# A change to a kernel

A Trainium2 kernel in raw Bass. Each change is traced through the code before it is run; then its result is given, and at the end why.

## The inputs

The reference program's inputs, by name, type and shape:

~~~text
x: float32 [4096, 256]
adj: float32 [4096, 4096]
L0_gnn_W: float32 [4, 64, 64]
L0_gnn_V: float32 [4, 2, 64, 1]
L0_gnn_enc_bn_gamma: float32 [256]
L0_gnn_enc_bn_beta: float32 [256]
L0_gnn_enc_mlp_W: float32 [256, 256]
L0_gnn_enc_mlp_b: float32 [256]
L0_gnn_enc_mlp_bn_gamma: float32 [256]
L0_gnn_enc_mlp_bn_beta: float32 [256]
L0_gnn_dec_mlp_W: float32 [256, 256]
L0_gnn_dec_mlp_b: float32 [256]
L0_gnn_dec_mlp_bn_gamma: float32 [256]
L0_gnn_dec_mlp_bn_beta: float32 [256]
~~~

## The kernel

This version passes the check below. Parts that the changes do not touch are left out, as marked.

~~~python
from contextlib import ExitStack
import concourse.bass as bass
from concourse import mybir
ALU = mybir.AluOpType
ACT = mybir.ActivationFunctionType
F32 = mybir.dt.float32
F16 = mybir.dt.float16
F8 = mybir.dt.float8e4
ds = bass.ds
P = 128
N = 4096
F = 256
H = 4
D = F // H
NT = N // P
NB = F // P
HP = 2
CH = 2048
NCH = N // CH
BK = 512
NC = N // BK
PASSES = NCH * NB
RING = 4
ITS = NT // RING
EPS_BN = 1e-6
EPS_LN = 1e-5
EPS_NORM = 1e-12
TINY = 1e-30
LO_SCALE = 2048.0
GI = 512
NG = N // GI
GT = GI // P
def build(nc, xT, x, adjT, W, WT, V, enc_g, enc_b, encm_WT, encm_bias, encm_g, encm_b,
          decm_WT, decm_bias, decm_g, decm_b, out):
    adj8 = nc.dram_tensor("adj8", [N, N // 4], F32, kind="Internal").ap()
    f1_d = nc.dram_tensor("f1_d", [H, N], F32, kind="Internal").ap()
    den_d = nc.dram_tensor("den_d", [H, N], F32, kind="Internal").ap()
    rec_d = nc.dram_tensor("rec_d", [H, N], F32, kind="Internal").ap()
    with ExitStack() as ctx:
        def sb(name, shape, dt=F32):
            return ctx.enter_context(nc.sbuf_tensor(name, shape, dt))
        def sem(name):
            return ctx.enter_context(nc.semaphore(name))
        vals = sb("vals", [P, NT, F])
        agg = sb("agg", [P, NB, N])
        ering = sb("ering", [P, RING, HP * CH])
        f1b = sb("f1b", [P, 2, HP, CH])
        io = sb("io", [P, 8192])
        vx = sb("vx", [P, RING, HP, D + 1])
        wm = sb("wm", [P, NB, P + 2 * H])
        wtbd = sb("wtbd", [P, NB, P])
        vbd = sb("vbd", [P, NB, 2 * H])
        wenc = sb("wenc", [P, NB, F])
        wdec = sb("wdec", [P, NB, F])
        cols = sb("cols", [P, NB, 8])
        f2h = sb("f2h", [P, NT, H])
# ... lines 57 to 63 left out
        bnc = sb("bnc", [P, 3, NB, 4])
# ... lines 65 to 68 left out
        ps = ctx.enter_context(nc.psum_tensor("ps", [P, 8, BK], F32))
        mask_w = io[:, 0:RING * CH // 4].rearrange("p (s n) -> p s n", s=RING)
        mask = io[:, 0:RING * CH // 4].bitcast(F8).rearrange("p (s n) -> p s n", s=RING)
        stage = io[:, 2048:6144].rearrange("p (s n) -> p s n", s=2)
        rden = io[:, 6144:8192]
        adjg_w = io[:, :].rearrange("p (s t n) -> p s t n", s=2, t=NT)
        adjg = io[:, :].bitcast(F8).rearrange("p (s t n) -> p s t n", s=2, t=NT)
        xTs = ering[:, 2:4, :]
        f1row = agg[0:H, 0, :]
        tmp_enc = io[:, 2048:6144].rearrange("p (a k n) -> p a k n", a=2, n=BK)
        tmp_dec = f1b[:, :, :, :].rearrange("p a h (k n) -> p a (h k) n", n=BK)
# ... lines 80 to 83 left out
        utmp = f1b[:, 1, :, :].rearrange("p h (k f) -> p (h k) f", f=F)
        ybuf = agg[:, 0, :].rearrange("p (k f) -> p k f", f=F)
        s = {k: sem(k) for k in (
            "zeroed", "w_in", "mlp_in", "cols_in", "ident_set", "ones_set",
            "wv_done", "wv_copied", "xw_full", "xw_free", "f1_full", "f1_copied", "f1_stored",
            "tanh_done", "e_ready", "p_ready", "e_used", "vx_ready", "mask_conv",
            "evacuated", "den_stored", "den_in", "rec_made", "rec_stored", "rden_in", "agg_done",
            "stats_done", "scaled", "bn_mv", "bn_sd", "bn_step", "xn_ready", "z_full", "z_free", "elu_step", "y_step0",
            "h_ready", "y_full", "y_free", "yc_ready", "tr_full", "tr_copied", "emb_ready",
            "xn_in", "sum_ready", "ln_aggr", "ln_sd", "ln_rec", "x1_done", "hi_made",
            "d_made", "lo_made", "u_full", "u_free", "lo_scaled", "deg_step", "deg_sqrt", "y_step",
            "y_sqrt", "y_ready", "fin_step", "held")}
        x_in = [sem(f"x_in{k}") for k in range(4)]
        f1_in = [sem(f"f1_in{b}") for b in range(2)]
        mask_in = [sem(f"mask_in{k}") for k in range(RING)]
        stage_in = [sem(f"stage_in{k}") for k in range(2)]
# ... lines 100 to 102 left out
        def first_visit(p):
            return p in (0, NB)
        def visit(p):
            return sum(first_visit(q) for q in range(p))
        def reload(p):
            return p - visit(p)
        def chunk(p):
            return (p % PASSES) // NB
        def pair(p):
            return p % NB
        def tile_of(it, u):
            return it * RING + u
        def evacuations(p):
            return 4 * (p + 1) if p < PASSES else 4 * PASSES + 2 * (p + 1 - PASSES)
        def very_first(p, it):
            return p == 0 and isinstance(it, int) and it == 0
        def held(eng):
            eng.sem_inc(s["held"], 1)
        block = ctx.enter_context(nc.Block())
        @block.sync
        def _(sp):
# ... lines 124 to 138 left out
            def store_f1(c):
                sp.wait_ge(s["f1_copied"], (c + 1) * NC // NCH)
                sp.dma_start(f1_d[:, c * CH:(c + 1) * CH], f1row[:, c * CH:(c + 1) * CH])\
                    .then_inc(s["f1_stored"], 16)
                sp.wait_ge(s["f1_stored"], 16 * (c + 1))
            def load_f1(p):
                for h in range(HP):
                    src = f1_d[pair(p) * HP + h:pair(p) * HP + h + 1, chunk(p) * CH:(chunk(p) + 1) * CH]
                    sp.dma_start(f1b[:, p % 2, h, :], src.to_broadcast([P, CH])).then_inc(f1_in[p % 2], 16)
# ... lines 148 to 150 left out
            def bring_adj(p, it):
# ... lines 152 to 160 left out
                store_adj8(p, tile_of(it, RING - 1), RING - 1)
            def store_adj8(p, n, slot):
                sp.wait_ge(s["mask_conv"], visit(p) * NT + n + 1)
                sp.dma_start(adj8[ds(n * P, P), chunk(p) * CH // 4:(chunk(p) + 1) * CH // 4], mask_w[:, slot, :])\
                    .then_inc(adj_stored[slot], 16)
            def load_masks(p, it):
                for u in range(RING):
                    n = tile_of(it, u)
                    sp.wait_ge(s["p_ready"], NT * p + n - RING + 1)
                    sp.dma_start(mask_w[:, u, :], adj8[ds(n * P, P), chunk(p) * CH // 4:(chunk(p) + 1) * CH // 4])\
                        .then_inc(mask_in[u], 16)
            def spread_den(p):
                sp.wait_ge(s["evacuated"], evacuations(p))
                for h in range(HP):
                    sp.dma_start(den_d[pair(p) * HP + h:pair(p) * HP + h + 1, chunk(p) * CH:(chunk(p) + 1) * CH],
                                 rden[D * h:D * h + 1, :]).then_inc(s["den_stored"], 16)
                sp.wait_ge(s["den_stored"], 32 * (p + 1))
                for h in range(HP):
                    src = den_d[pair(p) * HP + h, chunk(p) * CH:(chunk(p) + 1) * CH]
                    sp.dma_start(dsm[D * h:D * h + D, :], src.rearrange("(q c) -> q c", c=32))\
                        .then_inc(s["den_in"], 16)
            def spread_rec(p):
                sp.wait_ge(s["rec_made"], 2 * (p + 1))
                for h in range(HP):
                    dst = rec_d[pair(p) * HP + h, chunk(p) * CH:(chunk(p) + 1) * CH]
                    sp.dma_start(dst.rearrange("(q c) -> q c", c=32), rsm[D * h:D * h + D, :])\
                        .then_inc(s["rec_stored"], 16)
                sp.wait_ge(s["rec_stored"], 32 * (p + 1))
                load_rec(p)
            def load_rec(p):
                for h in range(HP):
                    src = rec_d[pair(p) * HP + h:pair(p) * HP + h + 1, chunk(p) * CH:(chunk(p) + 1) * CH]
                    sp.dma_start(rden[D * h:D * h + D, :], src.to_broadcast([D, CH])).then_inc(s["rden_in"], 16)
            for p in range(2 * PASSES):
                tiles = bring_adj if first_visit(p) else load_masks
                if p == 1:
                    for k in range(RING):
                        sp.wait_ge(adj_stored[k], 16 * ITS)
                if p == NB + 1:
                    for k in range(RING):
                        sp.wait_ge(adj_stored[k], 32 * ITS)
                tiles(p, 0)
                if p == 0:
                    store_f1(1)
                if 1 <= p <= PASSES:
                    spread_den(p - 1)
                if p == PASSES:
                    spread_rec(p - 1)
                if p > PASSES:
                    sp.wait_ge(s["agg_done"], p - 1)
                    load_rec(p - 1)
                tiles(p, 1)
                if 1 <= p < PASSES:
                    spread_rec(p - 1)
                if 1 <= p and p + 1 < 2 * PASSES:
                    sp.wait_ge(s["tanh_done"], NT * p)
                    load_f1(p + 1)
                with sp.Fori(2, ITS) as it:
                    tiles(p, it)
            sp.wait_ge(s["agg_done"], 2 * PASSES - 1)
            load_rec(2 * PASSES - 1)
            sp.wait_ge(s["e_used"], 2 * PASSES * NT)
            sp.dma_start(xn, x.rearrange("(t p) f -> p t f", p=P)).then_inc(s["xn_in"], 16)
            sp.wait_ge(s["agg_done"], 2 * PASSES)
            adj_v = adj8.rearrange("(t p) n -> p t n", p=P)
            def load_group(g, slot):
                sp.dma_start(adjg_w[:, slot, :, :], adj_v[:, :, ds(g * (GI // 4), GI // 4)]).then_inc(adjg_in[slot], 16)
            def store_group(g):
                for k in range(GT):
                    sp.wait_ge(s["y_ready"], GT * g + k + 1)
                    sp.dma_start(out[ds(g * GI + k * P, P), :], ybuf[:, k, :]).then_inc(out_free[k], 16)
# ... lines 232 to 243 left out
        def _(pool):
# ... lines 245 to 256 left out
            def steps(p, it):
                for u in range(RING):
                    n = tile_of(it, u)
                    m = NT * p + n
                    if not very_first(p, it):
                        pool.wait_ge(s["e_used"], m - RING + 1)
                    pool.tensor_copy(vx[:, u, :, 0:D],
                                     vals[:, ds(n, 1), pair(p) * P:(pair(p) + 1) * P]
                                     .rearrange("p a (h d) -> p (a h) d", h=HP)).then_inc(s["vx_ready"], 1)
            for p in range(2 * PASSES):
                if p == 0:
                    pool.wait_ge(s["xw_free"], NT)
                if p == PASSES:
                    pool.wait_ge(s["tr_copied"], NT // 2)
                steps(p, 0)
                with pool.Fori(1, ITS) as it:
                    steps(p, it)
        @block.scalar
        def _(act):
            def tanh(p, it, u):
                n = tile_of(it, u)
                m = NT * p + n
                if not very_first(p, it):
                    act.wait_ge(s["e_used"], m - RING + 1)
                elif u < 2:
                    act.wait_ge(s["xw_free"], n + 1)
                else:
                    act.wait_ge(s["xw_free"], NT)
                    act.wait_ge(s["f1_copied"], NC)
                for h in range(HP):
                    k = pair(p) * HP + h
                    last = act.activation(ering[:, u, h * CH:(h + 1) * CH], f1b[:, p % 2, h, :], ACT.Tanh,
                                          bias=f2h[:, ds(n, 1), k],
                                          scale=0.5)
                last.then_inc(s["tanh_done"], 1)
            def exp(p, n, slot):
                act.wait_ge(s["tanh_done"], NT * p + n + 1)
                act.activation(ering[:, slot, :], ering[:, slot, :], ACT.Exp, scale=0.5)\
                    .then_inc(s["e_ready"], 1)
            def steps(p, it):
                for u in range(RING):
                    tanh(p, it, u)
                    if not (very_first(p % PASSES, it) and u == 0):
                        exp(p, tile_of(it, u) - 1, (u - 1) % RING)
            def elu_parts(k, v, full, free, room, bank, tmp, slot, bias):
                act.wait_ge(s[full], k + 1)
                if not (isinstance(k, int) and k < 4):
                    act.wait_ge(s[room], k - 3)
                b = cols[:, v % 2, bias:bias + 1] if bias is not None else 0.0
                act.activation(tmp[:, 0, slot + v, :], ps[:, bank + v, :], ACT.Exp, bias=b)
                act.activation(tmp[:, 1, slot + v, :], ps[:, bank + v, :], ACT.Relu, bias=b).then_inc(s[free], 1)
            def bn_sqrt(k):
                act.wait_ge(s["bn_mv"], k + 1)
                act.activation(bnc[:, k, :, 0], mv[:, :, 1], ACT.Sqrt, bias=eps[:, 0:1]).then_inc(s["bn_sd"], 1)
            def encoder():
                def copy_transposed(c, v):
                    for q in range(2):
                        act.wait_ge(s["tr_full"], 2 * c + q + 1)
                        act.activation(vals[:, ds(4 * c + 2 * q, 2), :].rearrange("p a f -> p (a f)"),
                                       ps[:, 4 + 2 * v + q, :], ACT.Copy).then_inc(s["tr_copied"], 1)
                def piece(c, v):
                    for o in range(NB):
                        elu_parts(2 * c + o, 2 * v + o, "z_full", "z_free", "h_ready", 0, tmp_enc, 0, 2)
                for c in range(2):
                    piece(c, c)
                with act.Fori(1, NC // 2) as i:
                    for v in range(2):
                        piece(2 * i + v, v)
                        copy_transposed(2 * i + v - 2, v)
                for c in range(NC - 2, NC):
                    copy_transposed(c, c % 2)
            def decoder():
                def y_piece(c, v):
                    for o in range(NB):
                        elu_parts(2 * c + o, 2 * v + o, "y_full", "y_free", "yc_ready", 4, tmp_dec, 4, None)
                def z_piece(c, v):
                    for o in range(NB):
                        elu_parts(2 * NC + 2 * c + o, 2 * v + o, "z_full", "z_free", "h_ready", 0, tmp_dec, 0, 5)
                y_piece(0, 0)
                for c in range(2):
                    y_piece(c + 1, (c + 1) % 2)
                    z_piece(c, c)
                with act.Fori(1, NC // 2 - 1) as i:
                    for v in range(2):
                        y_piece(2 * i + v + 1, (v + 1) % 2)
                        z_piece(2 * i + v, v)
                y_piece(NC - 1, 1)
                z_piece(NC - 2, 0)
                z_piece(NC - 1, 1)
# ... lines 346 to 350 left out
            def ln_sqrt(g):
                act.wait_ge(s["ln_aggr"], 8 * (g + 1))
                act.activation(lnsd[:, 8 * g:8 * g + 8, 0], lnmv[:, 8 * g:8 * g + 8, 1], ACT.Sqrt,
                               bias=eps[:, 1:2]).then_inc(s["ln_sd"], 1)
            def hi(g):
                act.wait_ge(s["x1_done"], 8 * (g + 1))
                act.activation(x1s[:, 8 * g:8 * g + 8, 0:F], vals[:, 8 * g:8 * g + 8, :], ACT.Copy)\
                    .then_inc(s["hi_made"], 1)
            def lo(g):
                act.wait_ge(s["d_made"], g + 1)
                act.activation(x1s[:, 8 * g:8 * g + 8, F:2 * F], dtmp[:, 8 * (g % 2):8 * (g % 2) + 8, :],
                               ACT.Copy, scale=LO_SCALE).then_inc(s["lo_made"], 1)
            act.wait_ge(s["ones_set"], 4)
            for p in range(2 * PASSES):
                if p == PASSES:
                    exp(p - 1, NT - 1, RING - 1)
                act.wait_ge(f1_in[p % 2], 32 * (p // 2 + 1))
                steps(p, 0)
                if p == PASSES:
                    act.wait_ge(s["cols_in"], 16 * 8)
                    bn_sqrt(0)
                    encoder()
                    bn_sqrt(1)
                with act.Fori(1, ITS) as it:
                    steps(p, it)
            exp(2 * PASSES - 1, NT - 1, RING - 1)
            decoder()
            bn_sqrt(2)
            act.wait_ge(s["bn_step"], 4 * 3)
            for c in range(4):
                affine_out(c)
# ... lines 382 to 397 left out
            with act.Fori(0, NG) as g:
                for k in range(GT):
                    act.wait_ge(s["u_full"], GT * g + k + 1)
                    act.activation(utmp[:, k, :], ps[:, k, F:2 * F], ACT.Copy, scale=1.0 / LO_SCALE)\
                        .then_inc(s["lo_scaled"], 1)
                    act.activation(degs[:, k, 0:1], ps[:, 4 + k, 0:1], ACT.Sqrt).then_inc(s["deg_sqrt"], 1)
                    act.wait_ge(s["y_step"], 3 * (GT * g + k) + 3)
                    act.activation(degs[:, k, 7:8], lnmv[:, k, 1:2], ACT.Sqrt, bias=eps[:, 1:2])\
                        .then_inc(s["y_sqrt"], 1)
        @block.vector
        def _(dve):
# ... lines 409 to 411 left out
            def f1_rows(c):
                for u in range(4):
                    dve.wait_ge(s["f1_full"], 4 * c + u + 1)
                    dve.tensor_copy(agg[0:H, 0, (4 * c + u) * BK:(4 * c + u + 1) * BK], ps[0:H, u, :])\
                        .then_inc(s["f1_copied"], 1)
            f1_rows(0)
            with dve.Fori(0, ITS) as it:
                for u in range(RING):
# ... lines 420 to 423 left out
                    for b in range(NB):
                        last = dve.tensor_scalar(f2h[:, ds(n, 1), b * HP:(b + 1) * HP],
                                                 bank[:, b:b + 1, P + H + b * HP:P + H + (b + 1) * HP],
                                                 0.5, None, ALU.mult)
                    last.then_inc(s["xw_free"], 1)
            f1_rows(1)
            def masks(p, it, us=range(RING)):
                for u in us:
                    n = tile_of(it, u)
                    if first_visit(p):
                        dve.wait_ge(stage_in[u % 2], 16 * (visit(p) * NT // 2 + it * 2 + u // 2 + 1))
                        if not very_first(p, it):
                            dve.wait_ge(adj_stored[u], 16 * (visit(p) * ITS + it))
                        held(dve)
                        dve.tensor_copy(mask[:, u, :], stage[:, u % 2, :], saturate=False)\
                            .then_inc(s["mask_conv"], 1)
                        dve.wait_ge(s["mask_conv"], visit(p) * NT + n + 1)
                    else:
                        dve.wait_ge(mask_in[u], 16 * (reload(p) * ITS + it + 1))
                    dve.wait_ge(s["e_ready"], NT * p + n + 1)
                    held(dve)
                    e = ering[:, u, :].rearrange("p (h n) -> p h n", h=HP)
                    dve.tensor_tensor(e, e, mask[:, u:u + 1, :].to_broadcast([P, HP, CH]), ALU.mult)\
                        .then_inc(s["p_ready"], 1)
            def evacuate(p):
                dve.wait_ge(s["e_used"], NT * (p + 1))
                for h in range(HP):
                    rows = slice(D * h, D * h + D)
                    src = ps[0:D, 4 * h:4 * h + 4, :]
                    dve.tensor_copy(agg[rows, pair(p), chunk(p) * CH:(chunk(p) + 1) * CH]
                                    .rearrange("p (k n) -> p k n", k=4), src).then_inc(s["evacuated"], 1)
                    if p < PASSES:
                        dve.tensor_copy(rden[D * h:D * h + 1, :].rearrange("p (k n) -> p k n", k=4),
                                        ps[D:D + 1, 4 * h:4 * h + 4, :]).then_inc(s["evacuated"], 1)
            def reciprocals(p):
                dve.wait_ge(s["den_in"], 32 * (p + 1))
                dve.tensor_scalar(dsm[:, :], dsm[:, :], TINY, None, ALU.max).then_inc(s["rec_made"], 1)
                dve.wait_ge(s["rec_made"], 2 * p + 1)
                dve.reciprocal(rsm[:, :], dsm[:, :]).then_inc(s["rec_made"], 1)
            def normalise(p):
# ... lines 464 to 466 left out
                if p < PASSES:
                    dve.tensor_tensor(a, a, rden[:, :], ALU.mult).then_inc(s["agg_done"], 1)
                    dve.wait_ge(s["agg_done"], p + 1)
                    for k in range(4):
                        c = chunk(p) * 4 + k
                        last = dve.bn_stats(stats[:, pair(p), c, :], agg[:, pair(p), c * BK:(c + 1) * BK])
                    return last
                dve.tensor_tensor(a, a, rden[:, :], ALU.mult).then_inc(s["scaled"], 1)
                dve.wait_ge(s["scaled"], p - PASSES + 1)
                dve.tensor_scalar(a, a, bnc[:, 1, pair(p), 1:2], bnc[:, 1, pair(p), 3:4], ALU.mult, ALU.add)\
                    .then_inc(s["agg_done"], 1)
            step = [0]
            def link(ins):
                step[0] += 1
                ins.then_inc(s["bn_step"], 1)
                dve.wait_ge(s["bn_step"], step[0])
            def bn_coefficients(k, gamma, beta):
                for b in range(NB):
                    last = dve.bn_aggr(mv[:, b, :], stats[:, b, :, :].rearrange("p c s -> p (c s)"))
                last.then_inc(s["bn_mv"], 1)
                dve.wait_ge(s["bn_mv"], k + 1)
                dve.wait_ge(s["bn_sd"], k + 1)
                c = bnc[:, k, :, :]
                link(dve.reciprocal(c[:, :, 1], c[:, :, 0]))
                link(dve.tensor_tensor(c[:, :, 1], c[:, :, 1], cols[:, :, gamma], ALU.mult))
                link(dve.tensor_tensor(c[:, :, 2], mv[:, :, 0], c[:, :, 1], ALU.mult))
                link(dve.tensor_tensor(c[:, :, 3], cols[:, :, beta], c[:, :, 2], ALU.subtract))
# ... lines 494 to 516 left out
            def encoder():
                bn_coefficients(0, 0, 1)
                for cc in (slice(0, BK), slice(BK, N)):
                    for b in range(NB):
                        dve.tensor_scalar(agg[:, b, cc], agg[:, b, cc], bnc[:, 0, b, 1:2], bnc[:, 0, b, 3:4],
                                          ALU.mult, ALU.add).then_inc(s["xn_ready"], 1)
                dve.wait_ge(s["xn_ready"], 2 * NB)
                with dve.Fori(0, NC // 2) as i:
                    for v in range(2):
                        h_piece(0, 2 * i + v, v, tmp_enc, agg, agg)
                dve.wait_ge(s["h_ready"], 2 * NC)
                bn_coefficients(1, 3, 4)
            for p in range(2 * PASSES):
                if p == PASSES:
                    evacuate(p - 1)
                    masks(p, 0, (0, 1))
                    reciprocals(p - 1)
                    masks(p, 0, (2,))
                    normalise(p - 1).then_inc(s["stats_done"], 1)
                    dve.wait_ge(s["stats_done"], 1)
                    dve.wait_ge(s["cols_in"], 16 * 8)
                    encoder()
                    masks(p, 0, (3,))
                elif p:
                    masks(p, 0, (0,))
                    evacuate(p - 1)
# ... lines 543 to 565 left out
            def sums(g):
# ... lines 567 to 569 left out
                        last = dve.bn_stats(lnst[:, t, :], vals[:, t, :])
                    return last
                for j in range(4 * g, 4 * g + 4):
                    dve.wait_ge(s["tr_full"], 2 * NC + j + 1)
                    dve.tensor_tensor(vals[:, 2 * j:2 * j + 2, :].rearrange("p a f -> p (a f)"), ps[:, j % 8, :],
                                      xn[:, 2 * j:2 * j + 2, :].rearrange("p a f -> p (a f)"), ALU.add)\
                        .then_inc(s["sum_ready"], 1)
# ... lines 577 to 650 left out
        def _(pe):
# ... lines 652 to 657 left out
            def f1_rows(c):
                if c >= 4:
                    pe.wait_ge(s["f1_copied"], c - 3)
                if c % 2 == 0:
                    pe.wait_ge(x_in[c // 2], 16)
                for b in range(NB):
                    last = pe.matmul(ps[0:H, c % 4, :], wm[:, b, P:P + H], xTs[:, b, c * BK:(c + 1) * BK],
                                     start=(b == 0), stop=(b == NB - 1))
                last.then_inc(s["f1_full"], 1)
# ... lines 667 to 681 left out
            def steps(p, it):
                for u in range(RING):
                    n = tile_of(it, u)
                    m = NT * p + n
                    fixed = isinstance(it, int)
                    start, stop = fixed and it == 0 and u == 0, fixed and it == ITS - 1 and u == RING - 1
                    pe.wait_ge(s["vx_ready"], m + 1)
                    pe.wait_ge(s["p_ready"], m + 1)
                    for h in range(HP):
                        if start and p % PASSES:
                            before = evacuations(p - 1) - evacuations(p - 2) if p > 1 else 4
                            pe.wait_ge(s["evacuated"], evacuations(p - 1) - (HP - 1 - h) * before // HP)
                        for c in range(4):
                            last = pe.matmul(ps[0:D + 1, 4 * h + c, :], vx[:, u, h, :],
                                             ering[:, u, h * CH + c * BK:h * CH + (c + 1) * BK],
                                             start=start, stop=stop)
                    last.then_inc(s["e_used"], 1)
            def z_chunk(w, src, c, base):
                for o in range(NB):
                    k = base + 2 * c + o
                    if k >= 4:
                        pe.wait_ge(s["z_free"], k - 3)
                    for b in range(NB):
                        last = pe.matmul(ps[:, k % 4, :], w[:, b, o * P:(o + 1) * P],
                                         src[:, b, c * BK:(c + 1) * BK], start=(b == 0), stop=(b == NB - 1))
                    last.then_inc(s["z_full"], 1)
            def transposes(c, bank):
                for q in range(2):
                    for t in range(2):
                        for b in range(NB):
                            n = 4 * c + 2 * q + t
                            last = pe.transpose(ps[:, bank + q, t * F + b * P:t * F + (b + 1) * P],
                                                agg[:, b, n * P:(n + 1) * P], ident[:, :])
                    last.then_inc(s["tr_full"], 1)
            for p in range(2 * PASSES):
                if p == PASSES:
                    pe.wait_ge(s["mlp_in"], 32)
                    pe.wait_ge(s["ident_set"], 2)
                    pe.wait_ge(s["evacuated"], evacuations(p - 1))
                    for c in range(NC + 2):
                        if c < NC:
                            pe.wait_ge(s["xn_ready"], NB if c == 0 else 2 * NB)
                            z_chunk(wenc, agg, c, 0)
                        if c >= 2:
                            pe.wait_ge(s["h_ready"], 2 * (c - 1))
                            if c >= 4:
                                pe.wait_ge(s["tr_copied"], 2 * (c - 3))
                            transposes(c - 2, 4 + 2 * (c % 2))
                    pe.wait_ge(s["tr_copied"], 2 * NC)
                steps(p, 0)
                with pe.Fori(1, ITS - 1) as it:
# ... lines 733 to 771 left out
def kernel(x, adj, L0_gnn_W, L0_gnn_V, L0_gnn_enc_bn_gamma, L0_gnn_enc_bn_beta, L0_gnn_enc_mlp_W,
# ... lines 773 to 788 left out
    for name, a in host.items():
        a = np.ascontiguousarray(a)
        arrays[f"in_{name}"] = a
        args.append(nc.dram_tensor(f"in_{name}", a.shape, mybir.dt.from_np(a.dtype), kind="ExternalInput").ap())
    out = nc.dram_tensor("out", [N, F], F32, kind="ExternalOutput").ap()
# ... lines 794 to 797 left out
~~~

## The check

Each version is built for the chip and then run in the instruction-level simulator with its race detector on. The run must end, and the outputs must be finite and agree with the reference within bounds. A version can fail by a data race, a semaphore race, a deadlock, NaN or inf, wrong values, a read of memory that it has not written, or a refusal by the build. The simulator fills memory that was never written with NaN and refuses most reads of bytes that still belong to an earlier tile.

## Change 1, to the kernel above

~~~diff
--- before.py
+++ after.py
@@ -26,7 +26,10 @@
 EPS_LN = 1e-5
 EPS_NORM = 1e-12
 TINY = 1e-30
-LO_SCALE = 2048.0
+SCALE = 2048.0
+STORED = 3
+SPLIT = 1
+MADE = RING - 1
 GI = 512
 NG = N // GI
 GT = GI // P
@@ -34,6 +37,7 @@
           decm_WT, decm_bias, decm_g, decm_b, out):
     adj8 = nc.dram_tensor("adj8", [N, N // 4], F32, kind="Internal").ap()
     f1_d = nc.dram_tensor("f1_d", [H, N], F32, kind="Internal").ap()
+    e_d = nc.dram_tensor("e_d", [PASSES * ITS * P, 2 * HP * CH], F16, kind="Internal").ap()
     den_d = nc.dram_tensor("den_d", [H, N], F32, kind="Internal").ap()
     rec_d = nc.dram_tensor("rec_d", [H, N], F32, kind="Internal").ap()
     with ExitStack() as ctx:
@@ -46,7 +50,8 @@
         ering = sb("ering", [P, RING, HP * CH])
         f1b = sb("f1b", [P, 2, HP, CH])
         io = sb("io", [P, 8192])
-        vx = sb("vx", [P, RING, HP, D + 1])
+        vx = sb("vx", [P, RING, HP, P])
+        vd = sb("vd", [P, P])
         wm = sb("wm", [P, NB, P + 2 * H])
         wtbd = sb("wtbd", [P, NB, P])
         vbd = sb("vbd", [P, NB, 2 * H])
@@ -73,6 +78,9 @@
         rden = io[:, 6144:8192]
         adjg_w = io[:, :].rearrange("p (s t n) -> p s t n", s=2, t=NT)
         adjg = io[:, :].bitcast(F8).rearrange("p (s t n) -> p s t n", s=2, t=NT)
+        ering16 = ering[:, :, :].bitcast(F16)
+        split16 = io[:, 2048:6144].bitcast(F16)
+        vx16 = vx[:, :, :, :].rearrange("p s h m -> p s (h m)").bitcast(F16)
         xTs = ering[:, 2:4, :]
         f1row = agg[0:H, 0, :]
         tmp_enc = io[:, 2048:6144].rearrange("p (a k n) -> p a k n", a=2, n=BK)
@@ -88,11 +96,13 @@
             "wv_done", "wv_copied", "xw_full", "xw_free", "f1_full", "f1_copied", "f1_stored",
             "tanh_done", "e_ready", "p_ready", "e_used", "vx_ready", "mask_conv",
             "evacuated", "den_stored", "den_in", "rec_made", "rec_stored", "rden_in", "agg_done",
-            "stats_done", "scaled", "bn_mv", "bn_sd", "bn_step", "xn_ready", "z_full", "z_free", "elu_step", "y_step0",
+            "stats_done", "split_step", "e_split", "e_stored", "split_done", "vx_zero", "v_step",
+            "em_ready", "u_step", "bn_mv", "bn_sd", "bn_step", "xn_ready", "z_full", "z_free", "elu_step", "y_step0",
             "h_ready", "y_full", "y_free", "yc_ready", "tr_full", "tr_copied", "emb_ready",
             "xn_in", "sum_ready", "ln_aggr", "ln_sd", "ln_rec", "x1_done", "hi_made",
             "d_made", "lo_made", "u_full", "u_free", "lo_scaled", "deg_step", "deg_sqrt", "y_step",
             "y_sqrt", "y_ready", "fin_step", "held")}
+        e_loaded = sem("e_loaded")
         x_in = [sem(f"x_in{k}") for k in range(4)]
         f1_in = [sem(f"f1_in{b}") for b in range(2)]
         mask_in = [sem(f"mask_in{k}") for k in range(RING)]
@@ -112,6 +122,20 @@
             return p % NB
         def tile_of(it, u):
             return it * RING + u
+        def made(p, it, u):
+            if p < PASSES:
+                return NT * p + tile_of(it, u) + 1
+            return NT * PASSES + MADE * (ITS * (p - PASSES) + it) + u + 1
+        def made_before(p, it, u):
+            if p == PASSES and isinstance(it, int) and it == 0:
+                return NT * p - RING + u + 1
+            return made(p, it, u) - (RING if p < PASSES else MADE)
+        def computed(p, u):
+            return p < PASSES or u != STORED
+        def hi_lo(p):
+            if p < PASSES - 1:
+                return agg[:, 0, CH:N].bitcast(F16), agg[:, 1, CH:N].bitcast(F16)
+            return stage[:, 0, :].bitcast(F16), stage[:, 1, :].bitcast(F16)
         def evacuations(p):
             return 4 * (p + 1) if p < PASSES else 4 * PASSES + 2 * (p + 1 - PASSES)
         def very_first(p, it):
@@ -165,10 +189,31 @@
                     .then_inc(adj_stored[slot], 16)
             def load_masks(p, it):
                 for u in range(RING):
-                    n = tile_of(it, u)
-                    sp.wait_ge(s["p_ready"], NT * p + n - RING + 1)
-                    sp.dma_start(mask_w[:, u, :], adj8[ds(n * P, P), chunk(p) * CH // 4:(chunk(p) + 1) * CH // 4])\
-                        .then_inc(mask_in[u], 16)
+                    if computed(p, u):
+                        n = tile_of(it, u)
+                        sp.wait_ge(s["p_ready"], made_before(p, it, u))
+                        sp.dma_start(mask_w[:, u, :], adj8[ds(n * P, P), chunk(p) * CH // 4:(chunk(p) + 1) * CH // 4])\
+                            .then_inc(mask_in[u], 16)
+            def store_e(p, it):
+                sp.wait_ge(s["e_split"], ITS * p + it + 1)
+                for a in range(2):
+                    sp.dma_start(e_d[ds((ITS * p + it) * P, P), a * HP * CH:(a + 1) * HP * CH], hi_lo(p)[a])\
+                        .then_inc(s["e_stored"], 16)
+            def load_e(p, it):
+                sp.wait_ge(s["e_used"], NT * p + RING * it + STORED - RING + 1)
+                sp.dma_start(ering16[:, STORED, :], e_d[ds((ITS * (p - PASSES) + it) * P, P), :])\
+                    .then_inc(e_loaded, 16)
+            def after_tiles(p, it):
+                fixed = isinstance(it, int) and it == 0
+                if p < PASSES and fixed and p > 0:
+                    store_e(p - 1, ITS - 1)
+                elif p < PASSES and not fixed:
+                    store_e(p, it - 1)
+                if p == PASSES and fixed:
+                    store_e(p - 1, ITS - 1)
+                    sp.wait_ge(s["e_stored"], 32 * PASSES * ITS)
+                if p >= PASSES:
+                    load_e(p, it)
             def spread_den(p):
                 sp.wait_ge(s["evacuated"], evacuations(p))
                 for h in range(HP):
@@ -200,6 +245,7 @@
                     for k in range(RING):
                         sp.wait_ge(adj_stored[k], 32 * ITS)
                 tiles(p, 0)
+                after_tiles(p, 0)
                 if p == 0:
                     store_f1(1)
                 if 1 <= p <= PASSES:
@@ -210,13 +256,15 @@
                     sp.wait_ge(s["agg_done"], p - 1)
                     load_rec(p - 1)
                 tiles(p, 1)
+                after_tiles(p, 1)
                 if 1 <= p < PASSES:
                     spread_rec(p - 1)
                 if 1 <= p and p + 1 < 2 * PASSES:
-                    sp.wait_ge(s["tanh_done"], NT * p)
+                    sp.wait_ge(s["tanh_done"], made(p - 1, ITS - 1, RING - 1 if p <= PASSES else MADE - 1))
                     load_f1(p + 1)
                 with sp.Fori(2, ITS) as it:
                     tiles(p, it)
+                    after_tiles(p, it)
             sp.wait_ge(s["agg_done"], 2 * PASSES - 1)
             load_rec(2 * PASSES - 1)
             sp.wait_ge(s["e_used"], 2 * PASSES * NT)
@@ -260,13 +308,34 @@
                     m = NT * p + n
                     if not very_first(p, it):
                         pool.wait_ge(s["e_used"], m - RING + 1)
-                    pool.tensor_copy(vx[:, u, :, 0:D],
-                                     vals[:, ds(n, 1), pair(p) * P:(pair(p) + 1) * P]
-                                     .rearrange("p a (h d) -> p (a h) d", h=HP)).then_inc(s["vx_ready"], 1)
+                    v = vals[:, ds(n, 1), pair(p) * P:(pair(p) + 1) * P].rearrange("p a c -> p (a c)")
+                    if p < PASSES:
+                        pool.tensor_copy(vx[:, u, :, 0:D], v.rearrange("p (h d) -> p h d", h=HP))\
+                            .then_inc(s["vx_ready"], 1)
+                    elif u in (STORED, SPLIT):
+                        k = 2 * (ITS * (p - PASSES) + it) + (u > SPLIT)
+                        his = (vx16[:, u, 0:D], vx16[:, u, 3 * D:4 * D])
+                        for h in range(HP):
+                            pool.tensor_copy(his[h], v[:, h * D:(h + 1) * D]).then_inc(s["v_step"], 1)
+                        pool.wait_ge(s["v_step"], 4 * k + 2)
+                        held(pool)
+                        for h in range(HP):
+                            pool.tensor_tensor(vd[:, h * D:(h + 1) * D], v[:, h * D:(h + 1) * D], his[h],
+                                               ALU.subtract).then_inc(s["v_step"], 1)
+                        pool.wait_ge(s["v_step"], 4 * k + 4)
+                        held(pool)
+                        pool.tensor_scalar(vx16[:, u, D:3 * D], vd[:, :], SCALE, None, ALU.mult)\
+                            .then_inc(s["vx_ready"], 1)
+                    else:
+                        pool.tensor_copy(vx[:, u, 0, 0:D], v[:, 0:D])
+                        pool.tensor_copy(vx[:, u, 1, D:P], v[:, D:P]).then_inc(s["vx_ready"], 1)
             for p in range(2 * PASSES):
                 if p == 0:
                     pool.wait_ge(s["xw_free"], NT)
                 if p == PASSES:
+                    pool.wait_ge(s["e_used"], NT * PASSES)
+                    pool.memset(vx[:, :, :, :], 0.0).then_inc(s["vx_zero"], 1)
+                    pool.wait_ge(s["vx_zero"], 1)
                     pool.wait_ge(s["tr_copied"], NT // 2)
                 steps(p, 0)
                 with pool.Fori(1, ITS) as it:
@@ -286,18 +355,23 @@
                 for h in range(HP):
                     k = pair(p) * HP + h
                     last = act.activation(ering[:, u, h * CH:(h + 1) * CH], f1b[:, p % 2, h, :], ACT.Tanh,
-                                          bias=f2h[:, ds(n, 1), k],
-                                          scale=0.5)
+                                          bias=f2h[:, ds(n, 1), k], scale=0.5)
                 last.then_inc(s["tanh_done"], 1)
-            def exp(p, n, slot):
-                act.wait_ge(s["tanh_done"], NT * p + n + 1)
+            def exp(count, slot):
+                act.wait_ge(s["tanh_done"], count)
                 act.activation(ering[:, slot, :], ering[:, slot, :], ACT.Exp, scale=0.5)\
                     .then_inc(s["e_ready"], 1)
             def steps(p, it):
-                for u in range(RING):
+                slots = [u for u in range(RING) if computed(p, u)]
+                early = p == PASSES and isinstance(it, int) and it <= 1
+                for u in slots:
                     tanh(p, it, u)
-                    if not (very_first(p % PASSES, it) and u == 0):
-                        exp(p, tile_of(it, u) - 1, (u - 1) % RING)
+                    if u > 0:
+                        exp(made(p, it, u) - 1, u - 1)
+                    elif not (very_first(p, it) or early):
+                        exp(made(p, it, u) - 1, slots[-1])
+                if early and it == 0:
+                    exp(made(p, it, slots[-1]), slots[-1])
             def elu_parts(k, v, full, free, room, bank, tmp, slot, bias):
                 act.wait_ge(s[full], k + 1)
                 if not (isinstance(k, int) and k < 4):
@@ -309,11 +383,6 @@
                 act.wait_ge(s["bn_mv"], k + 1)
                 act.activation(bnc[:, k, :, 0], mv[:, :, 1], ACT.Sqrt, bias=eps[:, 0:1]).then_inc(s["bn_sd"], 1)
             def encoder():
-                def copy_transposed(c, v):
-                    for q in range(2):
-                        act.wait_ge(s["tr_full"], 2 * c + q + 1)
-                        act.activation(vals[:, ds(4 * c + 2 * q, 2), :].rearrange("p a f -> p (a f)"),
-                                       ps[:, 4 + 2 * v + q, :], ACT.Copy).then_inc(s["tr_copied"], 1)
                 def piece(c, v):
                     for o in range(NB):
                         elu_parts(2 * c + o, 2 * v + o, "z_full", "z_free", "h_ready", 0, tmp_enc, 0, 2)
@@ -322,9 +391,12 @@
                 with act.Fori(1, NC // 2) as i:
                     for v in range(2):
                         piece(2 * i + v, v)
-                        copy_transposed(2 * i + v - 2, v)
-                for c in range(NC - 2, NC):
-                    copy_transposed(c, c % 2)
+                bn_sqrt(1)
+                with act.Fori(0, 2) as i:
+                    for v in range(NC):
+                        act.wait_ge(s["tr_full"], NC * i + v + 1)
+                        act.activation(vals[:, ds(2 * (NC * i + v), 2), :].rearrange("p a f -> p (a f)"),
+                                       ps[:, v, :], ACT.Copy).then_inc(s["tr_copied"], 1)
             def decoder():
                 def y_piece(c, v):
                     for o in range(NB):
@@ -359,21 +431,21 @@
             def lo(g):
                 act.wait_ge(s["d_made"], g + 1)
                 act.activation(x1s[:, 8 * g:8 * g + 8, F:2 * F], dtmp[:, 8 * (g % 2):8 * (g % 2) + 8, :],
-                               ACT.Copy, scale=LO_SCALE).then_inc(s["lo_made"], 1)
+                               ACT.Copy, scale=SCALE).then_inc(s["lo_made"], 1)
             act.wait_ge(s["ones_set"], 4)
             for p in range(2 * PASSES):
                 if p == PASSES:
-                    exp(p - 1, NT - 1, RING - 1)
+                    exp(made(p - 1, ITS - 1, RING - 1), RING - 1)
                 act.wait_ge(f1_in[p % 2], 32 * (p // 2 + 1))
                 steps(p, 0)
                 if p == PASSES:
                     act.wait_ge(s["cols_in"], 16 * 8)
                     bn_sqrt(0)
                     encoder()
-                    bn_sqrt(1)
-                with act.Fori(1, ITS) as it:
+                    steps(p, 1)
+                with act.Fori(2 if p == PASSES else 1, ITS) as it:
                     steps(p, it)
-            exp(2 * PASSES - 1, NT - 1, RING - 1)
+            exp(made(2 * PASSES - 1, ITS - 1, MADE - 1), MADE - 1)
             decoder()
             bn_sqrt(2)
             act.wait_ge(s["bn_step"], 4 * 3)
@@ -398,7 +470,7 @@
             with act.Fori(0, NG) as g:
                 for k in range(GT):
                     act.wait_ge(s["u_full"], GT * g + k + 1)
-                    act.activation(utmp[:, k, :], ps[:, k, F:2 * F], ACT.Copy, scale=1.0 / LO_SCALE)\
+                    act.activation(utmp[:, k, :], ps[:, k, F:2 * F], ACT.Copy, scale=1.0 / SCALE)\
                         .then_inc(s["lo_scaled"], 1)
                     act.activation(degs[:, k, 0:1], ps[:, 4 + k, 0:1], ACT.Sqrt).then_inc(s["deg_sqrt"], 1)
                     act.wait_ge(s["y_step"], 3 * (GT * g + k) + 3)
@@ -429,6 +501,8 @@
             f1_rows(1)
             def masks(p, it, us=range(RING)):
                 for u in us:
+                    if not computed(p, u):
+                        continue
                     n = tile_of(it, u)
                     if first_visit(p):
                         dve.wait_ge(stage_in[u % 2], 16 * (visit(p) * NT // 2 + it * 2 + u // 2 + 1))
@@ -440,21 +514,57 @@
                         dve.wait_ge(s["mask_conv"], visit(p) * NT + n + 1)
                     else:
                         dve.wait_ge(mask_in[u], 16 * (reload(p) * ITS + it + 1))
-                    dve.wait_ge(s["e_ready"], NT * p + n + 1)
+                    dve.wait_ge(s["e_ready"], made(p, it, u))
                     held(dve)
                     e = ering[:, u, :].rearrange("p (h n) -> p h n", h=HP)
-                    dve.tensor_tensor(e, e, mask[:, u:u + 1, :].to_broadcast([P, HP, CH]), ALU.mult)\
-                        .then_inc(s["p_ready"], 1)
+                    m = mask[:, u:u + 1, :].to_broadcast([P, HP, CH])
+                    if p < PASSES:
+                        dve.tensor_tensor(e, e, m, ALU.mult).then_inc(s["p_ready"], 1)
+                        if u == STORED:
+                            keep(p, it)
+                    else:
+                        dve.scalar_tensor_tensor(out=e, in0=e, scalar=SCALE, in1=m, op0=ALU.mult, op1=ALU.mult)\
+                            .then_inc(s["p_ready"], 1)
+                        if u == SPLIT and not (p == PASSES and isinstance(it, int) and it == 0):
+                            split(p, it)
+            def keep(p, it):
+                k = ITS * p + it
+                hi, lo = hi_lo(p)
+                if not very_first(p, it):
+                    dve.wait_ge(s["e_stored"], 32 * k)
+                else:
+                    dve.wait_ge(s["f1_stored"], 32)
+                dve.wait_ge(s["p_ready"], made(p, it, STORED))
+                dve.tensor_scalar(hi, ering[:, STORED, :], SCALE, None, ALU.mult).then_inc(s["split_step"], 1)
+                dve.wait_ge(s["split_step"], k + 1)
+                dve.scalar_tensor_tensor(out=lo, in0=ering[:, STORED, :], scalar=SCALE, in1=hi,
+                                         op0=ALU.mult, op1=ALU.subtract).then_inc(s["e_split"], 1)
+            def split(p, it):
+                k = ITS * (p - PASSES) + it
+                dve.wait_ge(s["p_ready"], made(p, it, SPLIT))
+                dve.wait_ge(s["e_used"], NT * p + RING * it + SPLIT - RING + 1)
+                dve.tensor_copy(split16[:, 0:HP * CH], ering[:, SPLIT, :]).then_inc(s["split_step"], 1)
+                dve.wait_ge(s["split_step"], PASSES * ITS + k + 1)
+                dve.tensor_tensor(split16[:, HP * CH:2 * HP * CH], ering[:, SPLIT, :], split16[:, 0:HP * CH],
+                                  ALU.subtract).then_inc(s["split_done"], 1)
             def evacuate(p):
                 dve.wait_ge(s["e_used"], NT * (p + 1))
+                if p == PASSES - 2:
+                    dve.wait_ge(s["e_stored"], 32 * ITS * (p + 1))
                 for h in range(HP):
                     rows = slice(D * h, D * h + D)
-                    src = ps[0:D, 4 * h:4 * h + 4, :]
-                    dve.tensor_copy(agg[rows, pair(p), chunk(p) * CH:(chunk(p) + 1) * CH]
-                                    .rearrange("p (k n) -> p k n", k=4), src).then_inc(s["evacuated"], 1)
+                    a = agg[rows, pair(p), chunk(p) * CH:(chunk(p) + 1) * CH].rearrange("p (k n) -> p k n", k=4)
+                    banks = slice(4 * h, 4 * h + 4)
                     if p < PASSES:
+                        dve.tensor_copy(a, ps[0:D, banks, :]).then_inc(s["evacuated"], 1)
                         dve.tensor_copy(rden[D * h:D * h + 1, :].rearrange("p (k n) -> p k n", k=4),
-                                        ps[D:D + 1, 4 * h:4 * h + 4, :]).then_inc(s["evacuated"], 1)
+                                        ps[D:D + 1, banks, :]).then_inc(s["evacuated"], 1)
+                    else:
+                        k = HP * (p - PASSES) + h + 1
+                        dve.tensor_scalar(a, ps[D * (1 - h):D * (1 - h) + D, banks, :], 1.0 / SCALE, None, ALU.mult)\
+                            .then_inc(s["u_step"], 1)
+                        dve.wait_ge(s["u_step"], k)
+                        dve.tensor_tensor(a, ps[rows, banks, :], a, ALU.add).then_inc(s["evacuated"], 1)
             def reciprocals(p):
                 dve.wait_ge(s["den_in"], 32 * (p + 1))
                 dve.tensor_scalar(dsm[:, :], dsm[:, :], TINY, None, ALU.max).then_inc(s["rec_made"], 1)
@@ -471,10 +581,8 @@
                         c = chunk(p) * 4 + k
                         last = dve.bn_stats(stats[:, pair(p), c, :], agg[:, pair(p), c * BK:(c + 1) * BK])
                     return last
-                dve.tensor_tensor(a, a, rden[:, :], ALU.mult).then_inc(s["scaled"], 1)
-                dve.wait_ge(s["scaled"], p - PASSES + 1)
-                dve.tensor_scalar(a, a, bnc[:, 1, pair(p), 1:2], bnc[:, 1, pair(p), 3:4], ALU.mult, ALU.add)\
-                    .then_inc(s["agg_done"], 1)
+                dve.scalar_tensor_tensor(out=a, in0=a, scalar=1.0 / SCALE, in1=rden[:, :], op0=ALU.mult,
+                                         op1=ALU.mult).then_inc(s["agg_done"], 1)
             step = [0]
             def link(ins):
                 step[0] += 1
@@ -526,6 +634,11 @@
                         h_piece(0, 2 * i + v, v, tmp_enc, agg, agg)
                 dve.wait_ge(s["h_ready"], 2 * NC)
                 bn_coefficients(1, 3, 4)
+                for c in range(NC):
+                    for b in range(NB):
+                        a = agg[:, b, c * BK:(c + 1) * BK]
+                        dve.tensor_scalar(a, a, bnc[:, 1, b, 1:2], bnc[:, 1, b, 3:4], ALU.mult, ALU.add)\
+                            .then_inc(s["em_ready"], 1)
             for p in range(2 * PASSES):
                 if p == PASSES:
                     evacuate(p - 1)
@@ -536,7 +649,7 @@
                     dve.wait_ge(s["stats_done"], 1)
                     dve.wait_ge(s["cols_in"], 16 * 8)
                     encoder()
-                    masks(p, 0, (3,))
+                    split(p, 0)
                 elif p:
                     masks(p, 0, (0,))
                     evacuate(p - 1)
@@ -570,7 +683,7 @@
                         last = dve.bn_stats(lnst[:, t, :], vals[:, t, :])
                     return last
                 for j in range(4 * g, 4 * g + 4):
-                    dve.wait_ge(s["tr_full"], 2 * NC + j + 1)
+                    dve.wait_ge(s["tr_full"], NT // 2 + j + 1)
                     dve.tensor_tensor(vals[:, 2 * j:2 * j + 2, :].rearrange("p a f -> p (a f)"), ps[:, j % 8, :],
                                       xn[:, 2 * j:2 * j + 2, :].rearrange("p a f -> p (a f)"), ALU.add)\
                         .then_inc(s["sum_ready"], 1)
@@ -686,15 +799,31 @@
                     fixed = isinstance(it, int)
                     start, stop = fixed and it == 0 and u == 0, fixed and it == ITS - 1 and u == RING - 1
                     pe.wait_ge(s["vx_ready"], m + 1)
-                    pe.wait_ge(s["p_ready"], m + 1)
+                    if not computed(p, u):
+                        pe.wait_ge(e_loaded, 16 * (ITS * (p - PASSES) + it + 1))
+                    elif p >= PASSES and u == SPLIT:
+                        pe.wait_ge(s["split_done"], ITS * (p - PASSES) + it + 1)
+                    else:
+                        pe.wait_ge(s["p_ready"], made(p, it, u))
                     for h in range(HP):
                         if start and p % PASSES:
                             before = evacuations(p - 1) - evacuations(p - 2) if p > 1 else 4
                             pe.wait_ge(s["evacuated"], evacuations(p - 1) - (HP - 1 - h) * before // HP)
                         for c in range(4):
-                            last = pe.matmul(ps[0:D + 1, 4 * h + c, :], vx[:, u, h, :],
-                                             ering[:, u, h * CH + c * BK:h * CH + (c + 1) * BK],
-                                             start=start, stop=stop)
+                            bank = ps[:, 4 * h + c, :]
+                            at = h * CH + c * BK
+                            if p < PASSES:
+                                last = pe.matmul(bank[0:D + 1, :], vx[:, u, h, 0:D + 1], ering[:, u, at:at + BK],
+                                                 start=start, stop=stop)
+                            elif u not in (SPLIT, STORED):
+                                last = pe.matmul(bank, vx[:, u, h, :], ering[:, u, at:at + BK],
+                                                 start=start, stop=stop)
+                            else:
+                                parts = ering16[:, u, :] if u == STORED else split16
+                                for a in range(2):
+                                    last = pe.matmul(bank, vx16[:, u, h * P:(h + 1) * P],
+                                                     parts[:, a * HP * CH + at:a * HP * CH + at + BK],
+                                                     start=start, stop=stop and a == 1)
                     last.then_inc(s["e_used"], 1)
             def z_chunk(w, src, c, base):
                 for o in range(NB):
@@ -718,15 +847,15 @@
                     pe.wait_ge(s["mlp_in"], 32)
                     pe.wait_ge(s["ident_set"], 2)
                     pe.wait_ge(s["evacuated"], evacuations(p - 1))
-                    for c in range(NC + 2):
-                        if c < NC:
-                            pe.wait_ge(s["xn_ready"], NB if c == 0 else 2 * NB)
-                            z_chunk(wenc, agg, c, 0)
-                        if c >= 2:
-                            pe.wait_ge(s["h_ready"], 2 * (c - 1))
-                            if c >= 4:
-                                pe.wait_ge(s["tr_copied"], 2 * (c - 3))
-                            transposes(c - 2, 4 + 2 * (c % 2))
+                    for c in range(NC):
+                        pe.wait_ge(s["xn_ready"], NB if c == 0 else 2 * NB)
+                        z_chunk(wenc, agg, c, 0)
+                    pe.wait_ge(s["z_free"], 2 * NC)
+                    for c in range(NC):
+                        pe.wait_ge(s["em_ready"], 2 * c + 2)
+                        if c >= 4:
+                            pe.wait_ge(s["tr_copied"], 2 * (c - 3))
+                        transposes(c, 2 * (c % 4))
                     pe.wait_ge(s["tr_copied"], 2 * NC)
                 steps(p, 0)
                 with pe.Fori(1, ITS - 1) as it:
~~~

### Trace

1. Hunks in order.
- Constants: `LO_SCALE` becomes `SCALE`; `STORED = 3`, `SPLIT = 1`, `MADE = 3`.
- New DRAM `e_d` [4096, 8192] F16; `vx` widened to [P,4,2,128]; new `vd` [P,128].
- Views `ering16`, `split16` (io words 2048–6143), `vx16`; new semaphores; helpers `made`, `made_before`, `computed`, `hi_lo`.
- SP: `load_masks` skips slot 3 from pass 4; `store_e`, `load_e`, `after_tiles`; new count for `load_f1`.
- Pool: hi/lo values for slots 1 and 3, memset of `vx` at pass 4.
- ACT: `exp` by count, three slots per trip from pass 4, encoder copies moved behind `bn_sqrt(1)`.
- DVE: `keep`, `split`, two-part `evacuate`, one-step `normalise`, batch norm applied in `encoder`; `split(p, 0)` replaces `masks(p, 0, (3,))`.
- PE: F16 matmuls, full 128-row banks, all transposes after all z chunks.

2. Space. Bytes per partition: vals, agg, f1b and io 32768 each, ering 65536: 196608. Then vx 4096, vd 512, wm 1088, wtbd 1024, vbd 64, wenc and wdec 4096, cols 64, f2h 512, bnc 96: 208160. The Trainium skill's SBUF page gives about 208 KiB usable, so about 4,700 remain for the unprinted small tensors. Growth is 2016 + 512 = 2528. The total cannot be closed. Names seen (stats 384, mv 16, dsm and rsm 128 each, lnst and lnmv about 1 KiB, an identity of 512, lnsd, degs) suggest it fits.

3. Counts. `made(3,7,3)` = 128. Pass 4 makes three per trip: `made(4,0,2)` = 131, `made(4,1,0)` = 132, `made(4,7,2)` = 152, `made(5,0,0)` = 153. `made_before(4,0,u)` = 125+u names the pass-3 user of slot u; `made_before(4,1,0)` = 129 is trip 0 slot 0. `made_before(5,0,0)` = 150 is pass 4, trip 7, slot 0. Each mask slot's last reader is named exactly.

4. ACT. At pass 4, `exp(128, 3)` runs first. Trip 0: tanh 0; tanh 1, exp(129, 0); tanh 2, exp(130, 1); then exp(131, 2) before the encoder. Trip 1 is `early`, so slot 0 adds no exp; slot 1 gives exp(132, 0). Trip 2, slot 0: exp(134, 2), which is trip 1's last. Pass 5 opens with exp(152, 2). No tile is missed or repeated; DVE's `masks(4, 0, (2,))` gets `e_ready` 131 before ACT enters the encoder.

5. `keep` scratch. Passes 0 to 2 write `agg[:, 0/1, CH:N]`. Is the f1 row still there? `keep(0,0)` waits `f1_stored` 32, whose second store SP issues after `tiles(0,0)`. The last line of `bring_adj` waits for slot 3's `mask_conv`, which DVE makes before `keep`. No cycle. `evacuate(2)`, the first write of chunk 1, waits `e_stored` 32·8·3 = 768; its store(2,7) is issued in `after_tiles(3,0)`, behind loads needing only `p_ready` 96. `evacuate(3)` is later still.

6. A middle trip, p=1, it=3: `keep` has k=11 and waits 352. SP's `load_masks(1,3)` needs only trip 2 products, then `store_e(1,2)` needs `e_split` 11, made by trip 2. The waits descend. At p=2, `bring_adj(2,1)` needs slot 3's conversion in trip 1, before `keep(2,1)`; `store_e(2,0)` then frees it. Two stores share `e_stored`, but only full multiples of 32 are awaited and no newer pair can be issued before that wait, so the DMA page's early-fill warning does not bite.

7. Pass 3 uses `stage`, 2048 words a slot, 4096 F16, matching HP·CH. Stage was last read by DVE's pass-2 copies, each followed by a `mask_conv` wait. ACT's `tmp_enc` covers the same bytes: SP waits `e_stored` 1024 before `spread_den(3)`, and the encoder needs `rden_in` from that chain, through `normalise(3)` and `xn_ready`. Ordered.

8. `load_e(4,0)` waits `e_used` 128 and follows SP's wait for `e_split` 32, so `keep(3,7)` has left slot 3. `load_e(4,1)` waits 132, so a single DMA is outstanding on `e_loaded`; PE's wait is 16, then 32. Row width 8192 F16 equals 4096 words. SP sits at `load_e(4,1)` until the encoder ends; `load_rec(3)` was issued earlier inside `spread_rec(3)`, so the encoder does not need SP again on the printed lines. At p=5, `load_e(5,0)` waits 160, the end of pass 4, before `load_rec(4)`; PE's pass-4 work does not depend on that load.

9. `split`. k=0: `p_ready` 130, `e_used` 126, `split_step` 33 after keep's 32. At k=1 it waits `e_used` 130, the previous slot 1 matmuls. Its first write comes after `encoder`, where `h_ready` 16 closes reads of `tmp_enc`. ACT's next tanh on slot 1 waits for that tile's `e_used`, and PE waited `split_done` first, so DVE's reads of `ering[:, 1]` are finished. Overlap with `adjg` is closed by `agg_done` 8.

10. Pool. `vx16[:, u]` holds hi0 at 0–63, lo 64–191, hi1 192–255: all 256 elements read are written. h=0 gives [hi, lo] and h=1 gives [lo, hi], matching `D * (1 - h)`. Slots 0 and 2 leave the other half at the memset zeros. `v_step` is 4 per use: slot 1 of trip 0 waits 2 and 4, slot 3 waits 6 and 8. Is `vd` overwritten while the previous scaling reads it? Each Q7 core serves its own partitions and, per the tensor page, is strictly FIFO; the wait at 4k+2 also follows two later instructions. The same holds for the unsignalled first copy in the `else` branch.

11. Encoder. PE waits `z_free` 16 before transposes reuse banks 0–7. Chunk c fills banks 2(c%4)+q, index 2c+q; ACT copies index 8i+v from bank v to vals tiles 2·index. Chunk 4 waits `tr_copied` 2. `em_ready` 2c+2 covers both blocks; it needs `bn_sd` 2 from `bn_sqrt(1)`, which ACT now issues before any copy. The pass-4 Pool waits `tr_copied` 16. No cycle.

12. PE and evacuation. F16 and fp32 matmuls add into one fp32 bank; `start` is only on slot 0 of trip 0 and covers all 128 rows, so no later row group is left uncleared. `evacuate` takes one PSUM input per instruction and waits `u_step` 1, 2, … between writing and rereading `a`. `evacuated` gains 2 per pass, agreeing with `evacuations`; PE's h=0 wait is one less than the total, so banks 0–3 are free.

13. Arithmetic. Products carry 2048; e lies between exp(-0.5) and exp(0.5), so 2048·e is below 3400, inside F16. Lo terms carry another 2048, removed in `evacuate`; `normalise` removes the first. Batch norm before aggregation equals batch norm after it, since the weights sum to one. Stored tiles are masked already, because `keep` follows the product.

14. Forecast. No fault is found. The riskiest new access is `keep` writing into `agg` and `stage`; `dve.wait_ge(s["e_stored"], 32 * k)`, the wait in `evacuate(2)` and SP's full wait at pass 4 close it. The remaining doubts are the SBUF total and unprinted lines of `rest` and `h_piece`.

Verdict before the run: it passes the check (chance of passing: 80 in 100).

### Result

The version failed with a data race.

~~~text
RaceCondition: Single-core race (core 0)
WRITE(ering) without proper synchronization with prior op READ(ering) which is DVE instruction #115, but this WRITE is only synchronized with DVE instructions through #113.
Prior Instruction I-3415 : DVE TensorScalarPtr wait:S[split_step]>=1 out=[dt.float16@agg_set+12288:[[16384, 128], [1, 4096]]] in=[dt.float32@ering_set+12288:[[16384, 128], [1, 4096]], 2048, dt.float16@agg_set+4096:[[16384, 128], [1, 4096]]] op0=AluOpType.mult reverse0=False op1=AluOpType.subtract reverse1=False apply_transpose=False is_tensor_scalar_addr=False is_scalar_tensor_tensor=True is_tensor_tensor_scan=False negate_second_output=False  update:S[e_split]++1
Current Instruction I-2057 : ACT Activation out=[dt.float32@ering_set+12288:[[16384, 128], [1, 2048]]] in=[dt.float32@f1b_set:[[8192, 128], [1, 2048]], dt.float32@f2h_set:R[Activation_tmp_2055][[128, 128], [4, 1]], 0.5, 0] func=ActivationFunctionType.Tanh 
~~~

## Trying a fix

The READ is DVE #115, the second instruction of `keep(0, 0)`, which takes `ering[:, STORED, :]` and raises `e_split`. The WRITE is ACT's next `tanh` on slot 3. That `tanh` waits only for `e_used`, and PE's slot 3 matmuls wait for `p_ready`, raised by the product before `keep`; so `e_used` can arrive while `keep` still reads. Change 1 set this off by calling `keep(p, it)` after the product. Slot 1 differs: PE waits for `split_done`. The repair must order `tanh` after the preceding `keep`. Trip `it` of pass p needs `e_split` at `ITS * p + it`, also across passes. Waiting in ACT leaves PE's matmuls free of `keep`. From pass 4 slot 3 is filled by `load_e`, which follows SP's `e_split` wait for 32.

~~~diff
--- before.py
+++ after.py
@@ -348,4 +348,6 @@
                 if not very_first(p, it):
                     act.wait_ge(s["e_used"], m - RING + 1)
+                    if u == STORED:
+                        act.wait_ge(s["e_split"], ITS * p + it)
                 elif u < 2:
                     act.wait_ge(s["xw_free"], n + 1)
~~~

The wait counts the keep of the preceding trip, whose second instruction is the last DVE read of slot 3. No cycle appears: that keep needs the store of the trip before it, which SP issues once slot 3's conversion is made, and DVE makes that conversion before keep. The added wait names only earlier work. What remains is a second fault hidden behind this one, in the unprinted lines or in the new pass 4 paths. Chance of passing: 77 in 100.

The patched version passed the check.

The run confirms the patch; it was not run on a chip. The added wait cures the fault and gives up only the overlap of ACT's tanh in slot 3, and of what ACT issues behind it such as the exp of slot 2, with the preceding `keep`. PE could wait for `e_split` before its slot 3 matmuls instead, holding them back. "which SP issues once slot 3's conversion is made" is true in passes 0 and 2; in passes 1 and 3 `load_masks` converts nothing and waits for `p_ready`.

## Why change 1 failed

The rule comes from the message and from the Trainium skill's overview page: engines run in parallel and order only through semaphores, so a writer needs a chain from every reader. Before the change the product was DVE's last access to the slot, and the chain through PE covered it. The same order is missing on a chip: a late `keep` could put values of the next tile into `e_d`.

The trace in hindsight. No step followed ACT's tanh back into slot 3 after `keep`. Step 14 named `keep` as the riskiest access, but closed only its writes to `agg` and `stage`, so its "No fault is found" is the false sentence. Step 8 did ask this for the load ("`keep(3,7)` has left slot 3"), and step 9 for slot 1. For slot 3 in passes 0 to 3, setting PE's `else` branch, `pe.wait_ge(s["p_ready"], made(p, it, u))`, beside `act.wait_ge(s["e_used"], m - RING + 1)` shows the hole; the patched version keeps both lines and adds the missing link after the second.

The sums recounted in steps 2, 3, 5, 6 and 9 hold. Step 7's order also has a printed link it did not quote: `reciprocals` waits `den_in`, which SP issues after `e_stored` 1024.

To carry over. When a change adds a reader of a ring slot after the instruction whose semaphore releases that slot to its consumer, check that the next writer's wait chain includes the new reader's completion, not just the consumer's.
